# Keeping all of x resident in SBUF, with the expert weights laid over its early strips, and the loads, constants and waits that go with it

A Trainium2 kernel in raw Bass, reviewed for correctness before it was run.

## The reference

~~~python
import numpy as np
import jax
import jax.numpy as jnp
def _softmax(x, axis=-1):
    return jax.nn.softmax(x, axis=axis)
def _gelu(x):
    return jax.nn.gelu(x, approximate=True)
def _silu(x):
    return jax.nn.silu(x)
def _sigmoid(x):
    return jax.nn.sigmoid(x)
def _layernorm(x, axis=-1, eps=1e-5):
    m = jnp.mean(x, axis=axis, keepdims=True)
    v = jnp.var(x, axis=axis, keepdims=True)
    return (x - m) / jnp.sqrt(v + eps)
def _scatter_add(tgt, idx, src, axis=0):
    return tgt.at[idx].add(src)
def _segment_sum(src, seg, n):
    return jax.ops.segment_sum(src, seg, n)
kernel_name = 'mk_adj_ffn_d1_adj_256_29fe9d'
def setup_inputs(seed: int = 0):
    np.random.seed(seed)
    _w = jnp.asarray
    def _rec_inputs():
        import jax
        import jax.numpy as jnp
        _gk = jax.random.key(seed)
        x = -0.0005207 + 1.001 * jax.random.normal(jax.random.fold_in(_gk, 1), (8192, 256), jnp.float32)
        _a = jax.random.bernoulli(jax.random.fold_in(_gk, 2), 0.000488281, (8192, 8192))
        adj = _a.astype(jnp.int32)
        return x, adj
    x, adj = _rec_inputs()
    def _L0_gnn_setup():
        import jax, jax.numpy as jnp
        import numpy as np
        ALPHA = 0.2
        MASK_VAL = -9000000000000000.0
        key = jax.random.key(seed)
        k1, k2, k3, k4 = jax.random.split(key, 4)
        N, Fin, Fout = (8192, 256, 256)
        h = jax.random.normal(k1, (N, Fin), dtype=jnp.float32)
        adj = jax.random.randint(k2, (N, N), 0, 2, dtype=jnp.int32)
        W = jax.random.normal(k3, (Fin, Fout), dtype=jnp.float32) * 0.06
        a = jax.random.normal(k4, (2 * Fout, 1), dtype=jnp.float32) * 0.06
        return {'h': h, 'adj': adj, 'W': W, 'a': a}
    _L0_gnn_all = _L0_gnn_setup()
    _L0_gnn_in = {k: v for k, v in _L0_gnn_all.items() if k in ('W', 'a', )}
    del _L0_gnn_all
    def _L0_ffn_setup():
        import jax, jax.numpy as jnp
        import numpy as np
        B, K, D = (512, 16, 256)
        E = 32
        H = int(D * 0.25)
        key = jax.random.key(seed)
        ks = jax.random.split(key, 7)
        d_rs = D ** (-0.5)
        h_rs = H ** (-0.5)
        x = jax.random.normal(ks[0], (B, K, D), dtype=jnp.float32)
        router_w = jax.random.uniform(ks[1], (E, D), jnp.float32, -d_rs, d_rs)
        router_b = jax.random.uniform(ks[2], (E,), jnp.float32, -d_rs, d_rs)
        W1 = jax.random.uniform(ks[3], (E, D, H), jnp.float32, -h_rs, h_rs)
        b1 = jax.random.uniform(ks[4], (E, H), jnp.float32, -h_rs, h_rs)
        W2 = jax.random.uniform(ks[5], (E, H, D), jnp.float32, -d_rs, d_rs)
        b2 = jax.random.uniform(ks[6], (E, D), jnp.float32, -d_rs, d_rs)
        return {'x': x, 'router_w': router_w, 'router_b': router_b, 'W1': W1, 'b1': b1, 'W2': W2, 'b2': b2}
    _L0_ffn_all = _L0_ffn_setup()
    _L0_ffn_in = {k: v for k, v in _L0_ffn_all.items() if k in ('router_w', 'router_b', 'W1', 'b1', 'W2', 'b2', )}
    del _L0_ffn_all
    return {
        "x": x,
        "adj": adj,
        "L0_gnn_W": _L0_gnn_in["W"],
        "L0_gnn_a": _L0_gnn_in["a"],
        "L0_ffn_router_w": _L0_ffn_in["router_w"],
        "L0_ffn_router_b": _L0_ffn_in["router_b"],
        "L0_ffn_W1": _L0_ffn_in["W1"],
        "L0_ffn_b1": _L0_ffn_in["b1"],
        "L0_ffn_W2": _L0_ffn_in["W2"],
        "L0_ffn_b2": _L0_ffn_in["b2"],
    }
def reference(x, adj, L0_gnn_W, L0_gnn_a, L0_ffn_router_w, L0_ffn_router_b, L0_ffn_W1, L0_ffn_b1, L0_ffn_W2, L0_ffn_b2):
    import jax
    import jax.numpy as jnp
    def _L0_gnn_ref(h, adj, W, a):
        import jax, jax.numpy as jnp
        import numpy as np
        ALPHA = 0.2
        MASK_VAL = -9000000000000000.0
        Fout = W.shape[1]
        Wh = h @ W
        a1, a2 = (a[:Fout, 0], a[Fout:, 0])
        e = (Wh @ a1)[:, None] + (Wh @ a2)[None, :]
        e = jnp.where(e > 0, e, ALPHA * e)
        e = jnp.where(adj > 0, e, MASK_VAL)
        attention = jax.nn.softmax(e, axis=1)
        h_prime = attention @ Wh
        return jax.nn.elu(h_prime)
    def _L0_ffn_ref(x, router_w, router_b, W1, b1, W2, b2):
        import jax, jax.numpy as jnp
        import numpy as np
        B, K, D = (512, 16, 256)
        E = 32
        H = int(D * 0.25)
        xf = x.reshape(-1, D)
        logits = xf @ router_w.T + router_b
        idx = jnp.argmax(logits, axis=-1)
        w1t = jnp.take(W1, idx, axis=0)
        h = jnp.einsum('nd,ndh->nh', xf, w1t) + jnp.take(b1, idx, axis=0)
        h = jax.nn.relu(h)
        w2t = jnp.take(W2, idx, axis=0)
        out = jnp.einsum('nh,nhd->nd', h, w2t) + jnp.take(b2, idx, axis=0)
        out = jax.nn.relu(out)
        return out.reshape(x.shape)
    x = x + _L0_gnn_ref(_layernorm(x, axis=-1), adj, L0_gnn_W, L0_gnn_a)
    x = x + _L0_ffn_ref((_layernorm(x, axis=-1))[None], L0_ffn_router_w, L0_ffn_router_b, L0_ffn_W1, L0_ffn_b1, L0_ffn_W2, L0_ffn_b2)[0]
    return x
_drawn_inputs = setup_inputs
def setup_inputs(seed=0):
    import zlib
    import numpy as np
    out = dict(_drawn_inputs(seed))
    spreads = {}
    factors = {'L0_ffn_b1': 6.415}
    for name, (base, spread) in spreads.items():
        noise = np.random.default_rng([zlib.crc32(name.encode()), seed]).standard_normal(out[name].shape)
        drawn = base * np.exp(spread * noise) if base else spread * noise
        out[name] = jnp.asarray(drawn.astype(out[name].dtype))
    for name, factor in factors.items():
        out[name] = (out[name] * factor).astype(out[name].dtype)
    return out
~~~

## The kernel before

This version passed the check below.

Parts that the change does not touch are left out, as marked.

~~~python
import concourse.bass as bass
from concourse import mybir
from collections import namedtuple
from contextlib import ExitStack
P = 128
D = 256
DH = D // P
E = 32
H = 64
ROW = 260
Q = 4
TOP = 8
K = 16
KD = 5
KT = K - KD
GATHERS = KD + 1
RING = 12
STORES = 3
TAIL = 3
FOLD = 8
GROUP = 8
EPS = 1e-5
ALPHA = 0.2
MASK_VAL = -9000000000000000.0
NO_TOKEN = 1.0e6
Does = namedtuple("Does", "ahead search decode attend fetch prepare load post place")
def gat_moe(nc, x, adj, gW, ga, rw, rb, W1, b1, W2, b2, out, table, region):
    f32, i32, u32 = mybir.dt.float32, mybir.dt.int32, mybir.dt.uint32
    bf16, f8 = mybir.dt.bfloat16, mybir.dt.float8e4
    ALU, ACT, AX = mybir.AluOpType, mybir.ActivationFunctionType, mybir.AxisListType
    N = x.shape[0]
    NS = N // P
    NG = NS // GROUP
    LAG = NG // 2
    C = N // Q
    WORDS = C // FOLD
    CAND = K * FOLD
    UNIT = 4096
    NONE_WORD = 2.75 - 2 ** FOLD
    SPAN = N + 2 * P
    BLOCKS = NS + E - 1
    NULL_ROW = E // 2 * SPAN
    assert RING % STORES == 0 and RING % 2 == 0 and TAIL % STORES == 0 and 2 * GROUP >= GROUP + GATHERS and BLOCKS // RING <= E and LAG % 2 == 0 and NS % (2 * GROUP) == 0 and NS >= LAG + 4 and 3 * RING <= BLOCKS <= P
    ctx = ExitStack()
    with ctx:
        def sb(name, shape, dt=f32):
            return ctx.enter_context(nc.sbuf_tensor(name, shape, dt))
        def ps(name, shape, dt=f32):
            return ctx.enter_context(nc.psum_tensor(name, shape, dt))
        def sem(name):
            return ctx.enter_context(nc.semaphore(name))
# ... lines 52 to 72 left out
        part_no = sb("part_no", [P, 1])
        pad_row = sb("pad_row", [P, ROW])
        w_aug = sb("w_aug", [P, DH, D + 2])
        w_raw = sb("w_raw", [P, DH, D])
        w_t = sb("w_t", [P, DH, D])
        a_sb = sb("a_sb", [P, DH, 2])
        rw_sb = sb("rw_sb", [E, D])
        rw_t = sb("rw_t", [P, DH, E])
        rb_sb = sb("rb_sb", [P, E])
        w1_sb = sb("w1_sb", [P, E, DH * H + 1])
        w2_sb = sb("w2_sb", [P, E, D])
        w1_flat = w1_sb[:, :, :].rearrange("p e n -> p (e n)")
        xg = [w1_flat[:, i * GROUP * D:(i + 1) * GROUP * D].rearrange("p (r d) -> p r d", r=GROUP) for i in range(2)]
        st = sb("st", [P, GROUP, 6])
        mv = sb("mv", [P, GROUP, 2])
        ve = sb("ve", [P, GROUP])
        rs = sb("rs", [P, GROUP])
        xn = [sb(f"xn{i}", [P, D]) for i in range(2)]
        xT = [sb(f"xT{i}", [P, DH, P]) for i in range(2)]
        xmean = sb("xmean", [P, DH])
        mean_sb = sb("mean_sb", [1, ROW])
        s1 = sb("s1", [P, NS])
# ... lines 95 to 124 left out
        G = [G_all[:, i * GROUP:i * GROUP + GATHERS, :] for i in range(2)]
        sc = sb("sc", [P, K])
        pen = sb("pen", [P, K])
        ee = sb("ee", [P, K])
        mx = sb("mx", [P, 1])
        nmx = sb("nmx", [P, 1])
        pr = sb("pr", [P, K])
        den = sb("den", [P, 1])
        rden = [sb(f"rden{i}", [P, 1]) for i in range(2)]
        diag = sb("diag", [P, 8, P])
        table_rows_sb = [G_all[:, i * GROUP:(i + 1) * GROUP, :] for i in range(2)]
        xr = [sb(f"xr{i}", [P, D]) for i in range(2)]
        hh = sb("hh", [P, D])
        um = sb("um", [P, D])
        ex = sb("ex", [P, D])
        el = sb("el", [P, D])
        st2 = sb("st2", [P, 6])
        ve2 = sb("ve2", [P, 1])
        x1 = [sb(f"x1{i}", [P, ROW]) for i in range(2)]
        xn2 = sb("xn2", [P, D])
        xT2 = sb("xT2", [P, DH, P])
# ... lines 146 to 164 left out
        steps_i = sb("steps_i", [1, 2], i32)
        scores = raw_all[:, :].bitcast(f32)
        adj_block = sb("adj_block", [P, P], i32)
        dsum = sb("dsum", [P, NS])
        dacc = sb("dacc", [P, D])
        flagm = sb("flagm", [P, 2])
        flagc = sb("flagc", [P, 2])
        flag_i = sb("flag_i", [1, 2], i32)
        xb = [sb(f"xb{i}", [P, ROW]) for i in range(RING)]
        xnb = [sb(f"xnb{i}", [P, D]) for i in range(2)]
        xTb = [sb(f"xTb{i}", [P, DH, P]) for i in range(2)]
        w1_b = [sb(f"w1_b{i}", [P, H + P]) for i in range(2)]
        hT = [sb(f"hT{i}", [P, P]) for i in range(2)]
        yb = [sb(f"yb{i}", [P, D]) for i in range(STORES)]
        tok = [sb(f"tok{i}", [P, 1], u32) for i in range(STORES)]
        psF = [ps(f"psF{i}", [P, 512]) for i in range(2)]
        psW = [ps(f"psW{i}", [P, 512]) for i in range(2)]
        psO = [ps(f"psO{i}", [P, 512]) for i in range(2)]
        psT = ps("psT", [P, 512])
# ... lines 184 to 246 left out
        d_pe = sem("d_pe")
        d_a = sem("d_a")
        v_plan = sem("v_plan")
        pe_plan = sem("pe_plan")
        pad_out = sem("pad_out")
        xb_in = [sem(f"xb_in{i}") for i in range(RING)]
        v_xb = sem("v_xb")
        pe_xb = sem("pe_xb")
        a_xb = sem("a_xb")
        w2_zero = sem("w2_zero")
        a_w1 = sem("a_w1")
        pe_h = sem("pe_h")
        a_hT = sem("a_hT")
        pe_y = sem("pe_y")
        v_y = sem("v_y")
        y_out = [sem(f"y_out{i}") for i in range(STORES)]
        VP = 8
        VE = 9
        VD = 12
        VS = 5
        VT = 4
        def groups(eng, step):
            for g in range(NG):
                step(g, g % 2, g // 2, g > 0, g + 1 < NG)
        def does(u):
            return Does(ahead=u + LAG + 1 < NS, search=u + LAG < NS, decode=u + LAG - 1 < NS, attend=u < NS, fetch=u + 1 < NS, prepare=u + 2 < NS, load=0 <= u < NS,
                        post=1 <= u < NS + 1, place=2 <= u < NS + 2)
        def rounds(eng, step):
            def peeled(u0, u1):
                for u in range(u0, u1):
                    step(u, u % 2, does(u))
            def loop(u0, u1):
                if u1 > u0:
                    with eng.Fori(u0 // 2, u1 // 2) as i:
                        for par in range(2):
# ... lines 282 to 289 left out
        DV_A = 7
        DV_STRIP = NS * DV_A + 2 + NS * 2 + 1
        PLAN_ROWS = 24
        PLAN_STEPS = PLAN_ROWS + 7
        TURNS = BLOCKS // RING
# ... lines 295 to 308 left out
            with eng.If(steps > TURNS * RING):
                for i in range(TURNS * RING, BLOCKS + TAIL):
                    step(i, i % RING, i // RING)
            return steps
        block = ctx.enter_context(nc.Block())
        @block.sync
        def _(sp):
            sp.dma_start(w_raw[:, :, :], gW.rearrange("(h p) n -> p h n", p=P)).then_inc(const_in, 16)
            def load_group(g, par, i):
                sp.wait_ge(v_xn, g * GROUP + GROUP)
                sp.nop(nofuse=True)
                sp.dma_start(xg[par][:, :, :],
                             x[bass.ds(g * GROUP * P, GROUP * P), :].rearrange("(r p) d -> p r d", p=P)
                             ).then_inc(xg_in[par], 16)
            def load_strip(t, quarters=range(Q)):
                for q in quarters:
                    sp.wait_ge(a_sg, t * Q + q + 1)
                    sp.nop(nofuse=True)
                    sp.dma_start(raw[q], adj[bass.ds(t * P, P), q * C:(q + 1) * C]).then_inc(raw_in[q], 16)
            def load_x(v, par):
                sp.wait_ge(v_post, v * VP + 3)
                sp.nop(nofuse=True)
                sp.dma_start(xr[par][:, :], x[bass.ds(v * P, P), :]).then_inc(xr_in[par], 16)
            def group(g, par, i, behind, ahead):
                load_group(g, par, i)
                load_strip(i, range(2 * par, 2 * par + 2))
            groups(sp, group)
            load_strip(LAG)
            def load_weights(part):
                if part == 0:
                    sp.wait_ge(v_xn, NS + 2 * GROUP)
                    sp.nop(nofuse=True)
                    sp.wait_ge(w2_zero, 1)
                    sp.nop(nofuse=True)
                    sp.dma_start(w2_sb[H:H + 1, :, :], b2.rearrange("(o e) n -> o e n", o=1)).then_inc(ffn_in, 16)
                    with nc.allow_non_contiguous_dma(reason="a small matrix, transposed"):
                        sp.dma_start(w1_sb[0:H, :, DH * H], b1.rearrange("e n -> n e")).then_inc(ffn_in, 16)
                quarter = E // LAG
                e = part * quarter
                sp.dma_start(w2_sb[0:H, e:e + quarter, :], W2[e:e + quarter].rearrange("e k n -> k e n")).then_inc(ffn_in, 16)
                for h in range(DH):
                    sp.dma_start(w1_sb[:, e:e + quarter, h * H:(h + 1) * H],
                                 W1[e:e + quarter, h * P:(h + 1) * P, :].rearrange("e p n -> p e n")).then_inc(ffn_in, 16)
            def load_pads(part):
                for e in range(part * E // LAG, (part + 1) * E // LAG):
                    at = e // 2 * SPAN + e % 2 * (SPAN - P)
                    sp.dma_start(region[at:at + P, :], pad_row[:, :]).then_inc(pad_out, 16)
            def step(u, par, do):
                if do.ahead:
                    load_strip(u + LAG + 1)
                if do.load:
                    load_x(u, par)
                if isinstance(u, int) and NS - LAG <= u < NS:
                    load_weights(u - NS + LAG)
                    load_pads(u - NS + LAG)
            rounds(sp, step)
            sp.wait_ge(v_flag, 6)
            sp.nop(nofuse=True)
            flag = sp.value_load(flag_i[0:1, 0:1], min_val=0, max_val=4 * P)
            with sp.If(flag > 0):
                def dense(t, par):
# ... lines 370 to 374 left out
                        sp.nop(nofuse=True)
                    with sp.Fori(0, NS) as b:
                        sp.wait_ge(d_v, t * DV_STRIP + NS * DV_A + 2 + b * 2 + 1)
                        sp.nop(nofuse=True)
                        sp.dma_start(G[0][:, 0, :], table[bass.ds(b * P, P), :]).then_inc(d_wh, 16)
                        sp.wait_ge(d_wh, (t * NS + b) * 16 + 16)
                        sp.nop(nofuse=True)
                    sp.wait_ge(v_post, (t + NS) * VP + 3)
                    sp.nop(nofuse=True)
                    sp.dma_start(xr[par][:, :], x[bass.ds(t * P, P), :]).then_inc(xr_in[par], 16)
                dense_strips(sp, dense)
                sp.wait_ge(sc_out[0], 16 * NS)
                sp.nop(nofuse=True)
                sp.wait_ge(sc_out[1], 16 * NS)
                sp.nop(nofuse=True)
            sp.wait_ge(v_plan, PLAN_STEPS)
            sp.nop(nofuse=True)
            sp.wait_ge(pad_out, 16 * E)
            sp.nop(nofuse=True)
# ... lines 394 to 399 left out
            def load_block(b, r, turn):
                row = sp.value_load(plan_i[0:1, bass.ds(b, 1)], min_val=0, max_val=NULL_ROW)
                sp.wait_ge(v_y, b + 1)
                sp.nop(nofuse=True)
                sp.dma_start(xb[r][:, :], region[bass.ds(row, P), :]).then_inc(xb_in[r], 16)
            blocks_loop(sp, [(load_block, 0)])
        @block.gpsimd
        def _(pool):
            pool.memset(ones_f[:, :], 1.0).then_inc(consts, 1)
            pool.memset(ones_b[:, :], 1.0).then_inc(consts, 1)
            pool.memset(ident[:, :], 0.0).then_inc(consts, 1)
            pool.memset(minus_half[:, :], -0.5).then_inc(consts, 1)
            pool.wait_ge(consts, 4)
# ... lines 413 to 443 left out
            for par in range(2):
                pool.dma_start(table[N:N + 1, par * (ROW // 2):(par + 1) * (ROW // 2)],
                               pad_row[0:1, 0:ROW // 2]).then_inc(tab_out[par], 16)
            def inverse_stds(g):
                pool.wait_ge(v_var, g + 1)
                pool.nop(nofuse=True)
                pool.tensor_tensor(rs[:, :], ve[:, :], minus_half[:, :], ALU.pow).then_inc(pl_rs, 1)
            inverse_stds(0)
            pool.dma_start(region[NULL_ROW:NULL_ROW + P, :], pad_row[:, :]).then_inc(null_out, 16)
            pool.wait_ge(pl_rs, 1)
            pool.nop(nofuse=True)
            pool.memset(w2_sb[H:P, :, :], 0.0).then_inc(w2_zero, 1)
            pool.wait_ge(w2_zero, 1)
            pool.nop(nofuse=True)
            last_row = pool.to_reg(N - 1)
            mean_row = pool.to_reg(N)
            last_region_row = pool.to_reg(NULL_ROW - 1)
            def group(g, par, i, behind, ahead):
                if ahead:
                    inverse_stds(g + 1)
                pool.wait_ge(v_wh, g * GROUP + GROUP + 2)
                pool.nop(nofuse=True)
                pool.dma_start(table[bass.ds(g * GROUP * P, GROUP * P), :].rearrange("(r p) d -> p r d", p=P),
# ... lines 467 to 479 left out
            def gather(par, k0, k1, done):
                for k in range(k0, k1):
                    pool.indirect_dma_start(
                        out=G[par][:, k, :], out_offset=None, in_=table[:, :],
                        in_offset=bass.IndirectOffsetOnAxis(ap=idx[par][:, k:k + 1], axis=0),
                        bounds_check=mean_row if k == 0 else last_row, oob_is_err=False).then_inc(done[par], 16)
            def gather_waits(u, par):
                pool.wait_ge(v_idx, u + 1)
# ... lines 488 to 490 left out
            def inverse_std(w, par):
                pool.wait_ge(v_post, w * VP + 2 * VP + 6)
                pool.nop(nofuse=True)
                pool.tensor_tensor(x1[par][:, D + 1:D + 2], ve2[:, :], minus_half[:, 0:1], ALU.pow).then_inc(pl_rs2, 1)
            def scatter(w, par):
                pool.wait_ge(v_place, w * VE + VE + VE)
# ... lines 497 to 544 left out
        def _(act):
# ... lines 546 to 640 left out
            def hidden(b, r, turn):
                act.wait_ge(pe_h, b + 1)
                act.wait_ge(a_w1, b + 1)
                act.activation(hT[r % 2][0:H, :], psH[r % 2][0:H, 0:P], ACT.Relu,
                               bias=w1_b[r % 2][0:H, DH * H:DH * H + 1]).then_inc(a_hT, 1)
            act.wait_ge(ffn_in, 16 * (2 + 3 * LAG))
            act.wait_ge(v_plan, PLAN_STEPS)
            blocks_loop(act, [(copy_xT, 1), (hidden, 2), (copy_w1, 0)])
        @block.vector
        def _(v):
# ... lines 651 to 663 left out
            v.memset(most_words[:, :], NONE_WORD).then_inc(v_const, 1)
            v.memset(pad_row[:, 0:D + 2], 0.0)
            v.memset(pad_row[:, D + 2:ROW], NO_TOKEN)
            v.memset(pen[:, :], 0.0)
            for i in range(3):
                v.memset(cum[i][:, :], 0.0)
            v.memset(mean_sb[:, :], 0.0)
            for par in range(2):
                v.memset(x1[par][:, :], 0.0)
                v.memset(hT[par][:, :], 1.0)
                v.memset(w1_b[par][:, :], 0.0)
            v.memset(w1_sb[:, E - 1, DH * H:DH * H + 1], 0.0)
            v.memset(slot_s[:, :], 0.0).then_inc(v_const, 1)
            v.memset(G_all[:, :, :], 0.0)
            v.wait_ge(consts, 19)
            v.tensor_copy(count[:, :], region_base[:, :]).then_inc(v_const, 1)
            for j in range(FOLD):
                v.tensor_scalar(fold_w[:, j, :], ident[:, :], float(1 << j), None, ALU.mult, saturate=False)
            for k in range(2):
                v.tensor_scalar(word_no[0:P // 2, :, k * half:(k + 1) * half],
                                slot_no[0:P // 2, 0:half].unsqueeze(1).to_broadcast([P // 2, Q, half]),
                                float(k * half), 1.0 / UNIT, ALU.add, ALU.mult).then_inc(v_fold_w, 1)
            for h in range(DH):
                v.wait_ge(pe_w, h + 1)
                v.tensor_copy(w_t[:, h, :], psT[:, 0:D]).then_inc(v_w, 1)
            for h in range(DH):
                v.tensor_copy(w_aug[:, h, 0:D], w_raw[:, h, :]).then_inc(v_w, 1)
            for h in range(DH):
                v.wait_ge(pe_w, DH + 1)
                v.tensor_copy(w_aug[:, h, D:D + 2], psL[:, 2 * h:2 * h + 2]).then_inc(v_w, 1)
            v.wait_ge(pe_w, DH + 2)
            v.tensor_copy(rw_t[:, :, :], psW[0][:, 0:DH * E].rearrange("p (h e) -> p h e", h=DH)).then_inc(v_w, 1)
            def search(t, q):
                v.wait_ge(pe_fold, t * 2 + q // 2 + 5)
                if q == 0 and (not isinstance(t, int) or t):
# ... lines 699 to 705 left out
            def merge_rest(t):
                v.wait_ge(v_dec, t * VD + 1)
                v.nop(nofuse=True)
                v.match_replace(rest_word[:, :], word16[:, 0:TOP], top_word[:, :, :].rearrange("p q n -> p (q n)"),
                                -float(2 ** FOLD)).then_inc(v_dec, 1)
            def merge_second(t):
                v.wait_ge(v_dec, t * VD + 2)
# ... lines 713 to 746 left out
            def decode_second(t):
                at = t * VD
                v.wait_ge(v_dec, at + 10)
                v.nop(nofuse=True)
                v.max(key16[:, TOP:K], key2[:, :]).then_inc(v_dec, 1)
            def decode_keep(t):
                at = t * VD
                v.wait_ge(v_dec, at + 11)
                v.tensor_copy(keys[:, bass.ds(t, 1), :], key16[:, :].unsqueeze(1)).then_inc(v_dec, 1)
            def group_stats(g, par, i, r):
                if r == 0:
                    v.wait_ge(xg_in[par], i * 16 + 16)
                    v.nop(nofuse=True)
                v.bn_stats(st[:, r, :], xg[par][:, r, :]).then_inc(v_st, 1)
            def group_variances(g):
                v.wait_ge(v_st, g * 2 * GROUP + GROUP)
                v.nop(nofuse=True)
                for r in range(GROUP):
                    v.bn_aggr(mv[:, r, :], st[:, r, :]).then_inc(v_st, 1)
                v.wait_ge(v_st, g * 2 * GROUP + 2 * GROUP)
                v.tensor_scalar(ve[:, :], mv[:, :, 1], EPS, None, ALU.add).then_inc(v_var, 1)
            def normalise(g, par, r):
                s = g * GROUP + r
                if r == 0:
                    v.wait_ge(pl_rs, g + 1)
                v.wait_ge(pe_xT, s + 1)
                if s >= 2:
                    v.wait_ge(pe_sum, s - 1)
                v.tensor_scalar(xn[r % 2][:, :], xg[par][:, r, :], mv[:, r, 0:1], rs[:, r:r + 1],
                                ALU.subtract, ALU.mult).then_inc(v_xn, 1)
            def table_rows(g, par, i, r):
                v.wait_ge(pe_wh, g * GROUP + r + 1 + 2)
                if r == 0:
                    v.wait_ge(tab_out[par], i * 16 + 16)
                v.tensor_copy(table_rows_sb[par][:, r, 0:D + 2], psW[r % 2][:, 0:D + 2]).then_inc(v_wh, 1)
            def prepare(g, par, i, behind, ahead):
                next_i = i if par == 0 else i + 1
                for r in range(GROUP):
# ... lines 785 to 858 left out
            def slot_scores(u, par, i16):
                v.wait_ge(gat[par], i16)
                v.wait_ge(pe_row_s, u)
                v.tensor_scalar(slot_s[:, :], slot_col[par][:, :], G[par][:, KD, D:D + 1], None, ALU.mult).then_inc(v_slot_s, 1)
            def penalties(u):
                v.tensor_scalar(pen[:, 1:K], keys[:, bass.ds(u, 1), 1:K].rearrange("p o k -> p (o k)"), 0.0,
                                MASK_VAL / ALPHA, ALU.is_equal, ALU.mult).then_inc(v_sm, 1)
            def softmax(u, par):
                at = u * VS
# ... lines 868 to 878 left out
            def row_weights(u, par):
# ... lines 880 to 883 left out
                v.tensor_tensor(diag[:, 0:KD, :], ident[:, :].unsqueeze(1).to_broadcast([P, KD, P]),
                                pr[:, 0:KD].unsqueeze(2).to_broadcast([P, KD, P]), ALU.mult).then_inc(v_diag, 1)
            def slot_weights(u, par):
                v.wait_ge(pe_slot_p, u + 1)
                v.tensor_tensor_reduce(out=slot_pick[:, :], in0=psW[1][:, 0:KT], in1=slot_col[par][:, :], scale=1.0,
                                       scalar=0.0, op0=ALU.mult, op1=ALU.add, accum_out=slot_p[:, :]).then_inc(v_diag, 1)
                v.wait_ge(v_diag, 3 * u + 2)
                v.tensor_scalar(diag[:, KD, :], to_row[par][:, :], slot_p[:, 0:1], None, ALU.mult).then_inc(v_diag, 1)
            def post_min(w):
                v.wait_ge(a_h, w + 3)
                v.tensor_scalar(um[:, :], hh[:, :], 0.0, None, ALU.min).then_inc(v_post, 1)
            def post_elu(w):
                v.wait_ge(a_ex, w + 1)
                v.scalar_tensor_tensor(out=el[:, :], in0=ex[:, :], scalar=-1.0, in1=hh[:, :],
                                       op0=ALU.add, op1=ALU.max).then_inc(v_post, 1)
            def post_x1(w, par, i16, stored=None):
                v.wait_ge(v_post, w * VP + 2 * VP + 2)
                v.wait_ge(xr_in[par], i16)
                if stored is not None:
                    v.wait_ge(sc_out[par], stored)
                v.tensor_tensor(x1[par][:, 0:D], el[:, :], xr[par][:, :], ALU.add).then_inc(v_post, 1)
            def post_stats(w, par):
                v.wait_ge(v_post, w * VP + 2 * VP + 3)
                v.bn_stats(st2[:, :], x1[par][:, 0:D]).then_inc(v_post, 1)
            def post_mean(w, par):
                v.wait_ge(v_post, w * VP + 2 * VP + 4)
                v.nop(nofuse=True)
                v.bn_aggr(x1[par][:, D:D + 2], st2[:, :]).then_inc(v_post, 1)
            def post_variance(w, par, strip):
                v.wait_ge(v_post, w * VP + 2 * VP + 5)
                v.tensor_scalar(ve2[:, :], x1[par][:, D + 1:D + 2], EPS, None, ALU.add).then_inc(v_post, 1)
                v.tensor_copy(x1[par][:, D + 2:D + 3], token_no[:, bass.ds(strip, 1)]).then_inc(v_post, 1)
            def post_norm(w, par):
                v.wait_ge(pl_rs2, w + 1)
                v.tensor_scalar(xn2[:, :], x1[par][:, 0:D], x1[par][:, D:D + 1], x1[par][:, D + 1:D + 2],
                                ALU.subtract, ALU.mult).then_inc(v_post, 1)
            def place_logits(w):
                v.wait_ge(pe_lg, w + 2)
                v.tensor_tensor(lg[:, :], psL[:, 0:E], rb_sb[:, :], ALU.add).then_inc(v_place, 1)
            def place_best(w):
                v.wait_ge(v_place, w * VE + VE + 1)
# ... lines 925 to 933 left out
            def place_one_hot(w):
                v.wait_ge(v_place, w * VE + VE + 4)
                v.scalar_tensor_tensor(out=oh[:, :], in0=expert_no[:, :], scalar=ef[:, 0:1], in1=direction[:, :],
                                       op0=ALU.is_equal, op1=ALU.mult).then_inc(v_place, 1)
            def place_ranks(w):
                v.wait_ge(pe_cum, w + 1)
# ... lines 940 to 944 left out
                                       op0=ALU.mult, op1=ALU.add, accum_out=posf[:, :]).then_inc(v_place, 1)
            def place_position(w, par):
                v.wait_ge(v_place, w * VE + VE + 8)
                v.scalar_tensor_tensor(out=posu[par][:, :], in0=posf[:, :], scalar=-1.0, in1=posf[:, :],
                                       op0=ALU.mult, op1=ALU.max).then_inc(v_place, 1)
            slots_of_rows(0, 0)
            indices(0, 0)
            rows_of_slots(0, 0)
            slots_of_rows(1, 1)
            def post_all(w, par, i16, strip):
                post_min(w)
                post_elu(w)
                post_x1(w, par, i16, i16 - 16)
                post_stats(w, par)
                post_mean(w, par)
                post_variance(w, par, strip)
                post_norm(w, par)
                place_logits(w)
                place_best(w)
                place_argmax(w)
                place_expert(w)
                place_one_hot(w)
# ... lines 967 to 969 left out
            def flag_parts():
                v.tensor_reduce(flagm[:, 0:1], keys[:, :, K - 1], AX.X, ALU.max).then_inc(v_flag, 1)
                v.tensor_reduce(flagm[:, 1:2], most_words[:, :], AX.X, ALU.max).then_inc(v_flag, 1)
                v.wait_ge(v_flag, 2)
                v.tensor_scalar(flagc[:, 0:1], flagm[:, 0:1], 0.0, None, ALU.is_gt).then_inc(v_flag, 1)
                v.tensor_scalar(flagc[:, 1:2], flagm[:, 1:2], NONE_WORD, None, ALU.is_gt).then_inc(v_flag, 1)
            def flag_sum():
                v.wait_ge(pe_flag, 1)
                v.tensor_reduce(most_tail[:, :], psW[0][0:1, P:P + NS], AX.X, ALU.max).then_inc(v_flag, 1)
                v.wait_ge(v_flag, 5)
                v.scalar_tensor_tensor(out=flag_i[0:1, 0:1], in0=most_tail[:, :], scalar=float(P), in1=psW[0][0:1, 2 * P:2 * P + 1],
                                       op0=ALU.is_gt, op1=ALU.add).then_inc(v_flag, 1)
            def half_up(u, par):
                return (u - par) * 8 + 16
            def half_done(w, par):
                return (w - par) * 8
            def step(u, par, do):
# ... lines 987 to 1005 left out
                    decode_columns(t - 1)
                    decode_keys(t - 1)
                if do.attend:
                    row_weights(u, par)
                if do.post:
                    post_elu(w)
                if do.decode:
                    decode_first(t - 1)
                if do.post:
                    post_x1(w, 1 - par, half_up(w, 1 - par), None if isinstance(w, int) and w < 2 else half_done(w, 1 - par))
                if do.attend:
                    slot_weights(u, par)
                if do.decode:
                    decode_rest(t - 1)
                if do.post:
                    post_stats(w, 1 - par)
                if do.decode:
                    decode_second(t - 1)
                if do.post:
# ... lines 1025 to 1057 left out
            with v.If(flag > 0):
# ... lines 1059 to 1061 left out
                def dense(t, par):
                    A = t * DV_STRIP + 1
                    with v.Fori(0, NS) as b:
                        at = A + b * DV_A
                        v.tensor_scalar(diag[:, 0, :], ident[:, :], s2[:, bass.ds(b, 1)], None, ALU.mult).then_inc(d_v, 1)
                        v.wait_ge(d_in, (t * NS + b) * 16 + 16)
                        v.tensor_scalar(diag[:, 2, :], adj_block[:, :], 0.0, None, ALU.is_gt).then_inc(d_v, 1)
                        v.wait_ge(d_v, at + 2)
                        v.wait_ge(d_pe, t * 3 * NS + b + 1)
                        v.tensor_scalar(diag[:, 3, :], psC[:, 0:P], s1[:, bass.ds(t, 1)], None, ALU.add).then_inc(d_v, 1)
                        v.tensor_scalar(diag[:, 4, :], diag[:, 2, :], -1.0, -MASK_VAL, ALU.add, ALU.mult).then_inc(d_v, 1)
                        v.wait_ge(d_v, at + 4)
# ... lines 1074 to 1085 left out
                    with v.Fori(0, NS) as b:
                        v.wait_ge(d_pe, t * 3 * NS + NS + b * 2 + 1)
                        v.tensor_copy(diag[:, 7, :], psT[:, 0:P]).then_inc(d_v, 1)
                        v.wait_ge(d_pe, t * 3 * NS + NS + b * 2 + 2)
                        v.tensor_tensor(dacc[:, :], dacc[:, :], psO[0][:, 0:D], ALU.add).then_inc(d_v, 1)
                    v.wait_ge(d_v, at + 2 + 2 * NS)
                    v.tensor_reduce(den[:, :], dsum[:, :], AX.X, ALU.add)
                    v.drain()
                    v.reciprocal(rden[0][:, :], den[:, :]).then_inc(d_v, 1)
                    post_all(t + NS, par, half_up(t, par) + 8 * NS, t)
                dense_strips(v, dense)
            n = 0
            def planned(ins):
                nonlocal n
                n += 1
                ins.then_inc(v_plan, 1)
                return n
            margin = E // 2
            sums = [c[:, margin:margin + E] for c in cum]
            nbf = sums[0]
            v.wait_ge(v_plan, planned(v.tensor_tensor(tokens[:, :], count[:, :], region_base[:, :], ALU.subtract)))
            v.wait_ge(v_plan, planned(v.tensor_tensor(tokens[:, :], tokens[:, :], direction[:, :], ALU.mult)))
            v.wait_ge(v_plan, planned(v.tensor_scalar(nbi[:, :], tokens[:, :], float(P - 1), None, ALU.add)))
            v.wait_ge(v_plan, planned(v.tensor_scalar(nbj[:, :], nbi[:, :], 7, None, ALU.arith_shift_right)))
            v.wait_ge(v_plan, planned(v.tensor_copy(nbf[:, :], nbj[:, :])))
            src = 0
            for shift in (1, 2, 4, 8, 16):
# ... lines 1113 to 1115 left out
                src = dst
            v.wait_ge(v_plan, planned(v.tensor_scalar(le[:, :], sums[src][:, :], part_no[:, 0:1], None, ALU.is_le)))
            v.wait_ge(v_plan, planned(v.tensor_reduce(plan[:, 0:1], le[:, :], AX.X, ALU.add)))
            def pick(col, row, of):
                v.wait_ge(v_plan, planned(v.tensor_tensor_reduce(out=le2[:, :], in0=row[:, :], in1=of[:, :], scale=1.0, scalar=0.0,
                                               op0=ALU.mult, op1=ALU.add, accum_out=plan[:, col:col + 1])))
            pick(1, le, nbf)
            v.wait_ge(v_plan, planned(v.tensor_scalar(plan[:, 2:3], plan[:, 1:2], part_no[:, 0:1], -float(P), ALU.subtract, ALU.mult)))
            v.wait_ge(v_plan, planned(v.tensor_scalar(le[:, :], expert_no[:, :], plan[:, 0:1], None, ALU.is_equal)))
            pick(3, le, direction)
            pick(4, le, first_block)
            v.wait_ge(v_plan, planned(v.scalar_tensor_tensor(out=lead[:, :], in0=nbf[:, :], scalar=float(P), in1=tokens[:, :],
                                                             op0=ALU.mult, op1=ALU.subtract)))
            pick(7, le, lead)
            v.wait_ge(v_plan, planned(v.tensor_tensor(plan[:, 2:3], plan[:, 2:3], plan[:, 7:8], ALU.subtract)))
            v.wait_ge(v_plan, planned(v.tensor_scalar(plan[:, 5:6], plan[:, 0:1], float(E), float(NULL_ROW), ALU.is_ge, ALU.mult)))
            v.wait_ge(v_plan, planned(v.tensor_tensor(plan[:, 2:3], plan[:, 2:3], plan[:, 3:4], ALU.mult)))
            v.wait_ge(v_plan, planned(v.tensor_tensor(plan[:, 4:5], plan[:, 4:5], plan[:, 5:6], ALU.add)))
# ... lines 1134 to 1161 left out
        def _(pe):
# ... lines 1163 to 1171 left out
            for fh in range(DH):
# ... lines 1173 to 1175 left out
                for kh in range(DH):
                    mm = pe.transpose(psT[:, kh * P:(kh + 1) * P], w_raw[:, kh, fh * P:(fh + 1) * P], ident[:, :])
                mm.then_inc(pe_w, 1)
            pe.wait_ge(v_w, DH)
            pe.nop(nofuse=True)
            for kh in range(DH):
                for fh in range(DH):
                    mm = pe.matmul(psL[:, 2 * kh:2 * kh + 2], w_t[:, fh, kh * P:(kh + 1) * P], a_sb[:, fh, :],
                                   start=(fh == 0), stop=(fh == DH - 1))
            mm.then_inc(pe_w, 1)
            for h in range(DH):
                mm = pe.transpose(psW[0][:, h * E:(h + 1) * E], rw_sb[:, h * P:(h + 1) * P], ident[0:E, 0:E])
            mm.then_inc(pe_w, 1)
            pe.wait_ge(v_w, 3 * DH)
            def transposes(s, r):
                pe.wait_ge(v_xn, s + 1 + 2 * GROUP)
                pe.wait_ge(a_xT, s + 1)
                pe.nop(nofuse=True)
                for h in range(DH):
                    mm = pe.transpose(psXn[r % 2][:, h * P:(h + 1) * P], xn[r % 2][:, h * P:(h + 1) * P], ident[:, :])
                mm.then_inc(pe_xT, 1)
                for h in range(DH):
                    mm = pe.matmul(psL[:, h:h + 1], xn[r % 2][:, h * P:(h + 1) * P], ones_f[:, 0:1], start=(s == 0 and h == 0), stop=(s == NS - 1 and h == DH - 1))
                mm.then_inc(pe_sum, 1)
            def table_rows(s, r):
                pe.wait_ge(a_xT, s + 3)
                pe.wait_ge(v_wh, s + 1)
                pe.nop(nofuse=True)
                for h in range(DH):
                    mm = pe.matmul(psW[r % 2][:, 0:D + 2], xT[r % 2][:, h, :], w_aug[:, h, :],
                                   start=(h == 0), stop=(h == DH - 1))
                mm.then_inc(pe_wh, 1)
            def fold(t, par, h):
                pe.wait_ge(a_sg, t * Q + 2 * h + 2 + Q)
# ... lines 1210 to 1212 left out
                for j in range(FOLD):
                    pe.matmul(words, fold_w[:, j, :], sg[par][:, 2 * h:2 * h + 2, j * WORDS:(j + 1) * WORDS],
                              start=(j == 0), stop=False)
                pe.matmul(words, share[:, :], word_no[:, 2 * h:2 * h + 2, :], start=False, stop=True).then_inc(pe_fold, 1)
            def group(g, par, i, behind, ahead):
                for r in range(GROUP):
                    transposes(g * GROUP + r, r)
# ... lines 1220 to 1228 left out
            for h in range(DH):
                mm = pe.matmul(psW[0][0:1, 0:D + 2], xmean[:, h:h + 1], w_aug[:, h, :],
                               start=(h == 0), stop=(h == DH - 1))
            mm.then_inc(pe_w, 1)
            pe.wait_ge(v_wh, NS + 3)
            def tail_ends(u):
# ... lines 1235 to 1359 left out
_INS = ["x", "adj", "L0_gnn_W", "L0_gnn_a", "L0_ffn_router_w", "L0_ffn_router_b",
        "L0_ffn_W1", "L0_ffn_b1", "L0_ffn_W2", "L0_ffn_b2"]
def kernel(**inputs):
# ... lines 1363 to 1367 left out
    for name in _INS:
        a = np.ascontiguousarray(inputs[name])
        arrays[f"in_{name}"] = a
        args.append(nc.dram_tensor(f"in_{name}", a.shape, mybir.dt.from_np(a.dtype), kind="ExternalInput").ap())
    N = arrays["in_x"].shape[0]
    args.append(nc.dram_tensor("out_x", (N, D), mybir.dt.float32, kind="ExternalOutput").ap())
    args.append(nc.dram_tensor("wh_table", (N + 1, ROW), mybir.dt.float32, kind="Internal").ap())
    args.append(nc.dram_tensor("regions", (E // 2 * (N + 2 * P) + P, ROW), mybir.dt.float32, kind="Internal").ap())
# ... lines 1376 to 1378 left out
~~~

## The change

The change loads x once into a resident `x_sb` and uses it for the first layernorm and for the residual add, so the second read of x from DRAM disappears. To pay for the space, `w1_sb` and `w2_sb` become views of the first strips of `x_sb`, loaded once those strips have had their residual add. The dense fallback borrows two `xb` buffers for its own x rows. The memset of the lower half of `w2_sb` goes away because `hT` now holds a one only on partition H and zeros below it.

~~~diff
--- before.py
+++ after.py
@@ -22,9 +22,9 @@
 EPS = 1e-5
 ALPHA = 0.2
 MASK_VAL = -9000000000000000.0
 NO_TOKEN = 1.0e6
-Does = namedtuple("Does", "ahead search decode attend fetch prepare load post place")
+Does = namedtuple("Does", "ahead search decode attend fetch prepare post place")
 def gat_moe(nc, x, adj, gW, ga, rw, rb, W1, b1, W2, b2, out, table, region):
     f32, i32, u32 = mybir.dt.float32, mybir.dt.int32, mybir.dt.uint32
     bf16, f8 = mybir.dt.bfloat16, mybir.dt.float8e4
     ALU, ACT, AX = mybir.AluOpType, mybir.ActivationFunctionType, mybir.AxisListType
@@ -78,12 +78,13 @@
         a_sb = sb("a_sb", [P, DH, 2])
         rw_sb = sb("rw_sb", [E, D])
         rw_t = sb("rw_t", [P, DH, E])
         rb_sb = sb("rb_sb", [P, E])
-        w1_sb = sb("w1_sb", [P, E, DH * H + 1])
-        w2_sb = sb("w2_sb", [P, E, D])
-        w1_flat = w1_sb[:, :, :].rearrange("p e n -> p (e n)")
-        xg = [w1_flat[:, i * GROUP * D:(i + 1) * GROUP * D].rearrange("p (r d) -> p r d", r=GROUP) for i in range(2)]
+        x_sb = sb("x_sb", [P, NS, D])
+        x_flat = x_sb[:, :, :].rearrange("p s d -> p (s d)")
+        w2_sb = x_flat[:, 0:E * D].rearrange("p (e n) -> p e n", e=E)
+        w1_sb = x_flat[:, E * D:E * D + E * (DH * H + 1)].rearrange("p (e n) -> p e n", e=E)
+        W_STRIP = (E * D + E * (DH * H + 1)) // D
         st = sb("st", [P, GROUP, 6])
         mv = sb("mv", [P, GROUP, 2])
         ve = sb("ve", [P, GROUP])
         rs = sb("rs", [P, GROUP])
@@ -132,9 +133,8 @@
         den = sb("den", [P, 1])
         rden = [sb(f"rden{i}", [P, 1]) for i in range(2)]
         diag = sb("diag", [P, 8, P])
         table_rows_sb = [G_all[:, i * GROUP:(i + 1) * GROUP, :] for i in range(2)]
-        xr = [sb(f"xr{i}", [P, D]) for i in range(2)]
         hh = sb("hh", [P, D])
         um = sb("um", [P, D])
         ex = sb("ex", [P, D])
         el = sb("el", [P, D])
@@ -170,8 +170,9 @@
         flagm = sb("flagm", [P, 2])
         flagc = sb("flagc", [P, 2])
         flag_i = sb("flag_i", [1, 2], i32)
         xb = [sb(f"xb{i}", [P, ROW]) for i in range(RING)]
+        xr = [xb[i][:, 0:D] for i in range(2)]
         xnb = [sb(f"xnb{i}", [P, D]) for i in range(2)]
         xTb = [sb(f"xTb{i}", [P, DH, P]) for i in range(2)]
         w1_b = [sb(f"w1_b{i}", [P, H + P]) for i in range(2)]
         hT = [sb(f"hT{i}", [P, P]) for i in range(2)]
@@ -252,9 +253,8 @@
         xb_in = [sem(f"xb_in{i}") for i in range(RING)]
         v_xb = sem("v_xb")
         pe_xb = sem("pe_xb")
         a_xb = sem("a_xb")
-        w2_zero = sem("w2_zero")
         a_w1 = sem("a_w1")
         pe_h = sem("pe_h")
         a_hT = sem("a_hT")
         pe_y = sem("pe_y")
@@ -268,9 +268,9 @@
         def groups(eng, step):
             for g in range(NG):
                 step(g, g % 2, g // 2, g > 0, g + 1 < NG)
         def does(u):
-            return Does(ahead=u + LAG + 1 < NS, search=u + LAG < NS, decode=u + LAG - 1 < NS, attend=u < NS, fetch=u + 1 < NS, prepare=u + 2 < NS, load=0 <= u < NS,
+            return Does(ahead=u + LAG + 1 < NS, search=u + LAG < NS, decode=u + LAG - 1 < NS, attend=u < NS, fetch=u + 1 < NS, prepare=u + 2 < NS,
                         post=1 <= u < NS + 1, place=2 <= u < NS + 2)
         def rounds(eng, step):
             def peeled(u0, u1):
                 for u in range(u0, u1):
@@ -314,32 +314,24 @@
         @block.sync
         def _(sp):
             sp.dma_start(w_raw[:, :, :], gW.rearrange("(h p) n -> p h n", p=P)).then_inc(const_in, 16)
             def load_group(g, par, i):
-                sp.wait_ge(v_xn, g * GROUP + GROUP)
-                sp.nop(nofuse=True)
-                sp.dma_start(xg[par][:, :, :],
+                sp.dma_start(x_sb[:, bass.ds(g * GROUP, GROUP), :],
                              x[bass.ds(g * GROUP * P, GROUP * P), :].rearrange("(r p) d -> p r d", p=P)
                              ).then_inc(xg_in[par], 16)
             def load_strip(t, quarters=range(Q)):
                 for q in quarters:
                     sp.wait_ge(a_sg, t * Q + q + 1)
                     sp.nop(nofuse=True)
                     sp.dma_start(raw[q], adj[bass.ds(t * P, P), q * C:(q + 1) * C]).then_inc(raw_in[q], 16)
-            def load_x(v, par):
-                sp.wait_ge(v_post, v * VP + 3)
-                sp.nop(nofuse=True)
-                sp.dma_start(xr[par][:, :], x[bass.ds(v * P, P), :]).then_inc(xr_in[par], 16)
             def group(g, par, i, behind, ahead):
                 load_group(g, par, i)
                 load_strip(i, range(2 * par, 2 * par + 2))
             groups(sp, group)
             load_strip(LAG)
             def load_weights(part):
                 if part == 0:
-                    sp.wait_ge(v_xn, NS + 2 * GROUP)
-                    sp.nop(nofuse=True)
-                    sp.wait_ge(w2_zero, 1)
+                    sp.wait_ge(v_post, W_STRIP * VP + 2 * VP + 3)
                     sp.nop(nofuse=True)
                     sp.dma_start(w2_sb[H:H + 1, :, :], b2.rearrange("(o e) n -> o e n", o=1)).then_inc(ffn_in, 16)
                     with nc.allow_non_contiguous_dma(reason="a small matrix, transposed"):
                         sp.dma_start(w1_sb[0:H, :, DH * H], b1.rearrange("e n -> n e")).then_inc(ffn_in, 16)
@@ -355,10 +347,8 @@
                     sp.dma_start(region[at:at + P, :], pad_row[:, :]).then_inc(pad_out, 16)
             def step(u, par, do):
                 if do.ahead:
                     load_strip(u + LAG + 1)
-                if do.load:
-                    load_x(u, par)
                 if isinstance(u, int) and NS - LAG <= u < NS:
                     load_weights(u - NS + LAG)
                     load_pads(u - NS + LAG)
             rounds(sp, step)
@@ -380,9 +370,9 @@
                         sp.wait_ge(d_wh, (t * NS + b) * 16 + 16)
                         sp.nop(nofuse=True)
                     sp.wait_ge(v_post, (t + NS) * VP + 3)
                     sp.nop(nofuse=True)
-                    sp.dma_start(xr[par][:, :], x[bass.ds(t * P, P), :]).then_inc(xr_in[par], 16)
+                    sp.dma_start(xr[par], x[bass.ds(t * P, P), :]).then_inc(xr_in[par], 16)
                 dense_strips(sp, dense)
                 sp.wait_ge(sc_out[0], 16 * NS)
                 sp.nop(nofuse=True)
                 sp.wait_ge(sc_out[1], 16 * NS)
@@ -449,13 +439,8 @@
                 pool.nop(nofuse=True)
                 pool.tensor_tensor(rs[:, :], ve[:, :], minus_half[:, :], ALU.pow).then_inc(pl_rs, 1)
             inverse_stds(0)
             pool.dma_start(region[NULL_ROW:NULL_ROW + P, :], pad_row[:, :]).then_inc(null_out, 16)
-            pool.wait_ge(pl_rs, 1)
-            pool.nop(nofuse=True)
-            pool.memset(w2_sb[H:P, :, :], 0.0).then_inc(w2_zero, 1)
-            pool.wait_ge(w2_zero, 1)
-            pool.nop(nofuse=True)
             last_row = pool.to_reg(N - 1)
             mean_row = pool.to_reg(N)
             last_region_row = pool.to_reg(NULL_ROW - 1)
             def group(g, par, i, behind, ahead):
@@ -669,14 +654,14 @@
                 v.memset(cum[i][:, :], 0.0)
             v.memset(mean_sb[:, :], 0.0)
             for par in range(2):
                 v.memset(x1[par][:, :], 0.0)
-                v.memset(hT[par][:, :], 1.0)
                 v.memset(w1_b[par][:, :], 0.0)
-            v.memset(w1_sb[:, E - 1, DH * H:DH * H + 1], 0.0)
             v.memset(slot_s[:, :], 0.0).then_inc(v_const, 1)
             v.memset(G_all[:, :, :], 0.0)
             v.wait_ge(consts, 19)
+            for par in range(2):
+                v.tensor_scalar(hT[par][H:P, :], part_no[H:P, 0:1].to_broadcast([P - H, P]), float(H), None, ALU.is_equal)
             v.tensor_copy(count[:, :], region_base[:, :]).then_inc(v_const, 1)
             for j in range(FOLD):
                 v.tensor_scalar(fold_w[:, j, :], ident[:, :], float(1 << j), None, ALU.mult, saturate=False)
             for k in range(2):
@@ -752,13 +737,15 @@
             def decode_keep(t):
                 at = t * VD
                 v.wait_ge(v_dec, at + 11)
                 v.tensor_copy(keys[:, bass.ds(t, 1), :], key16[:, :].unsqueeze(1)).then_inc(v_dec, 1)
+            def x_rows(s):
+                return x_sb[:, bass.ds(s, 1), :].rearrange("p o d -> p (o d)")
             def group_stats(g, par, i, r):
                 if r == 0:
                     v.wait_ge(xg_in[par], i * 16 + 16)
                     v.nop(nofuse=True)
-                v.bn_stats(st[:, r, :], xg[par][:, r, :]).then_inc(v_st, 1)
+                v.bn_stats(st[:, r, :], x_rows(g * GROUP + r)).then_inc(v_st, 1)
             def group_variances(g):
                 v.wait_ge(v_st, g * 2 * GROUP + GROUP)
                 v.nop(nofuse=True)
                 for r in range(GROUP):
@@ -771,9 +758,9 @@
                     v.wait_ge(pl_rs, g + 1)
                 v.wait_ge(pe_xT, s + 1)
                 if s >= 2:
                     v.wait_ge(pe_sum, s - 1)
-                v.tensor_scalar(xn[r % 2][:, :], xg[par][:, r, :], mv[:, r, 0:1], rs[:, r:r + 1],
+                v.tensor_scalar(xn[r % 2][:, :], x_rows(s), mv[:, r, 0:1], rs[:, r:r + 1],
                                 ALU.subtract, ALU.mult).then_inc(v_xn, 1)
             def table_rows(g, par, i, r):
                 v.wait_ge(pe_wh, g * GROUP + r + 1 + 2)
                 if r == 0:
@@ -895,14 +882,13 @@
             def post_elu(w):
                 v.wait_ge(a_ex, w + 1)
                 v.scalar_tensor_tensor(out=el[:, :], in0=ex[:, :], scalar=-1.0, in1=hh[:, :],
                                        op0=ALU.add, op1=ALU.max).then_inc(v_post, 1)
-            def post_x1(w, par, i16, stored=None):
+            def post_x1(w, par, rows, stored=None):
                 v.wait_ge(v_post, w * VP + 2 * VP + 2)
-                v.wait_ge(xr_in[par], i16)
                 if stored is not None:
                     v.wait_ge(sc_out[par], stored)
-                v.tensor_tensor(x1[par][:, 0:D], el[:, :], xr[par][:, :], ALU.add).then_inc(v_post, 1)
+                v.tensor_tensor(x1[par][:, 0:D], el[:, :], rows, ALU.add).then_inc(v_post, 1)
             def post_stats(w, par):
                 v.wait_ge(v_post, w * VP + 2 * VP + 3)
                 v.bn_stats(st2[:, :], x1[par][:, 0:D]).then_inc(v_post, 1)
             def post_mean(w, par):
@@ -950,12 +936,13 @@
             slots_of_rows(0, 0)
             indices(0, 0)
             rows_of_slots(0, 0)
             slots_of_rows(1, 1)
-            def post_all(w, par, i16, strip):
+            def post_all(w, par, loaded, stored, strip):
                 post_min(w)
                 post_elu(w)
-                post_x1(w, par, i16, i16 - 16)
+                v.wait_ge(xr_in[par], loaded)
+                post_x1(w, par, xr[par], stored)
                 post_stats(w, par)
                 post_mean(w, par)
                 post_variance(w, par, strip)
                 post_norm(w, par)
@@ -1011,9 +998,9 @@
                     post_elu(w)
                 if do.decode:
                     decode_first(t - 1)
                 if do.post:
-                    post_x1(w, 1 - par, half_up(w, 1 - par), None if isinstance(w, int) and w < 2 else half_done(w, 1 - par))
+                    post_x1(w, 1 - par, x_rows(w), None if isinstance(w, int) and w < 2 else half_done(w, 1 - par))
                 if do.attend:
                     slot_weights(u, par)
                 if do.decode:
                     decode_rest(t - 1)
@@ -1091,9 +1078,9 @@
                     v.wait_ge(d_v, at + 2 + 2 * NS)
                     v.tensor_reduce(den[:, :], dsum[:, :], AX.X, ALU.add)
                     v.drain()
                     v.reciprocal(rden[0][:, :], den[:, :]).then_inc(d_v, 1)
-                    post_all(t + NS, par, half_up(t, par) + 8 * NS, t)
+                    post_all(t + NS, par, half_up(t, par), half_done(t, par) + 8 * NS, t)
                 dense_strips(v, dense)
             n = 0
             def planned(ins):
                 nonlocal n
@@ -1193,10 +1180,13 @@
                 pe.nop(nofuse=True)
                 for h in range(DH):
                     mm = pe.transpose(psXn[r % 2][:, h * P:(h + 1) * P], xn[r % 2][:, h * P:(h + 1) * P], ident[:, :])
                 mm.then_inc(pe_xT, 1)
+                if s == 0:
+                    pe.matmul(psL[:, 0:DH], ident[:, :], pad_row[:, 0:DH], start=True, stop=False)
                 for h in range(DH):
-                    mm = pe.matmul(psL[:, h:h + 1], xn[r % 2][:, h * P:(h + 1) * P], ones_f[:, 0:1], start=(s == 0 and h == 0), stop=(s == NS - 1 and h == DH - 1))
+                    mm = pe.matmul(psL[:, h:h + 1], xn[r % 2][:, h * P:(h + 1) * P], ones_f[:, 0:1], start=False,
+                                   stop=(s == NS - 1 and h == DH - 1))
                 mm.then_inc(pe_sum, 1)
             def table_rows(s, r):
                 pe.wait_ge(a_xT, s + 3)
                 pe.wait_ge(v_wh, s + 1)
~~~

## The check

The check is the build for the chip, then a run in the instruction-level simulator with its race detector on. The run must end, and the outputs must be finite and agree with the reference within bounds. The ways it can end:

A. it passes
B. a data race: two accesses to the same memory (SBUF, PSUM or DRAM) that nothing orders, a PSUM bank conflict among them
C. a semaphore race: a wait that different increments can meet, or an increment or clear that is not ordered with a wait and can change what the wait sees
D. deadlock or hang: instructions wait on each other for ever, whether the build finds the cycle, the simulator stops, or the run times out
E. NaN or inf turns up in an output or on the way
F. wrong values: finite, but they differ from the reference by more than the check allows
G. a read of memory that was never written or still holds another tile's data, or an access out of bounds
H. the build refuses the kernel: no space, an operand or instruction that the hardware rules do not allow, or a check of the builder such as low-precision accumulation
I. the chip stops the program with an error

## The review, before the run

**x loads and `xg_in` (least trusted).** NS = 64, GROUP = 8 and NG = 8, so there are eight 1 MiB loads. They alternate between two semaphores: groups 0, 2, 4, 6 on `xg_in[0]` and 1, 3, 5, 7 on `xg_in[1]`.

The old `load_group` waited `v_xn >= g * GROUP + GROUP`. Given the 2*GROUP offset that PE's waits show, this meant group g-2 was already normalised. That wait protected the two-slot buffer. It also ensured that a semaphore never had two loads in flight.

The new `load_group` has no wait. `x_sb` has no slot to reuse, so the data needs none, but the semaphore still does. SP issues:
- x group 0 on `xg_in[0]`, then strip 0 quarters 0 and 1.
- x group 1 on `xg_in[1]`, then strip 0 quarters 2 and 3.
- x group 2 on `xg_in[0]`.

The only waits in between are `a_sg >= 1..4`. PE's fold waits for `t * Q + 2 * h + 2 + Q`, so `a_sg` starts with Q increments in hand. Those four waits therefore depend on no x load.

Groups 0 and 2 can both be in flight on `xg_in[0]`. DVE then runs `v.wait_ge(xg_in[par], i * 16 + 16)`, which is 16 for group 0. Some of group 2's increments can help to meet that wait while group 0's rows are still landing.

The Trainium skill's DMA page says completion is not FIFO per issuing engine, and asks for one semaphore per in-flight transfer. The kernel follows that rule with `raw_in[q]`, twelve `xb_in` and three `y_out`.

**Weights over x.** w2 takes 8192 floats and w1 4128, so the views end at float 12320. W_STRIP = 48, with 32 floats of strip 48 covered. `v_post >= 48*8 + 16 + 3` is exactly `post_x1(48)` complete. Later parts follow on SP in order. Strips 49 to 63 are never overwritten. SP reaches this at u = 60, while DVE needs only round 49, so there is no cycle.

**Bias row and stale rows.** `w2_sb[H+1:P]` keeps finite x values, and `hT` is zero there, so they add nothing. Row H is b2 times one. The b1 column on partitions H..P also keeps x. It reaches only output rows of psH that `hidden` does not read, so dropping the w1 memset is safe.

**`hT` constant.** `part_no` is fp32, and its use in the plan shows it is the partition number. The read stands after `consts >= 19`, though the line that fills it is not shown. Partitions 0:H are written by ACT before PE reads them under `a_hT`. Later `v_const` and `v_w` increments cover the DVE write.

**psL sums.** The zero matmul (`ident` by the zero part of `pad_row`) opens both columns with `start=True`. The 128 matmuls after it accumulate. `v_w >= 3 * DH` has already released psL, and `pad_row` is written before those increments.

**Residual add.** `x_rows(w)` uses the same dynamic slice and rearrange form as `keys`. Both inputs start at partition 0.

**Dense path.** `xr_in[par]` now counts only dense loads: `half_up(t, par)` gives 16, 32, and so on. `stored` is `half_done + 8*NS`, the same value as before. `xb` is refilled only after `v_plan`, behind the last `xr` read. At a mean of four neighbours per row this branch is unlikely to run.

**Space.** 65536 bytes come in and about 51328 go out, a net gain of roughly 14 KiB per partition. The visible tensors plus estimates for the hidden ones come to about 200 KiB of the 208 KiB usable. This is tight but plausible.

Numerics are otherwise unchanged. If the detector treats DMAs of one queue as FIFO, the version passes.

Chances: A 14%, B 7%, C 66%, D 1%, E 1%, F 3%, G 2%, H 5%, I 1%.

Forecast: C.

## The result

The version failed with a semaphore race.

~~~text
SemaphoreRace: DVE (I-3667) waits for semaphore $106 xg_in0 >= 16, which can be met by SP (I-53) (incremented it to 16) and also by SP (I-67) (incremented it to 32): on hardware the wait may pass after either.
~~~

## The repair

A later version passed the same check. Against the failing version:

~~~diff
--- before.py
+++ after.py
@@ -309,18 +309,20 @@
             with eng.If(steps > TURNS * RING):
                 for i in range(TURNS * RING, BLOCKS + TAIL):
                     step(i, i % RING, i // RING)
             return steps
         block = ctx.enter_context(nc.Block())
         @block.sync
         def _(sp):
             sp.dma_start(w_raw[:, :, :], gW.rearrange("(h p) n -> p h n", p=P)).then_inc(const_in, 16)
             def load_group(g, par, i):
+                sp.wait_ge(v_xn, g * GROUP + GROUP)
+                sp.nop(nofuse=True)
                 sp.dma_start(x_sb[:, bass.ds(g * GROUP, GROUP), :],
                              x[bass.ds(g * GROUP * P, GROUP * P), :].rearrange("(r p) d -> p r d", p=P)
                              ).then_inc(xg_in[par], 16)
             def load_strip(t, quarters=range(Q)):
                 for q in quarters:
                     sp.wait_ge(a_sg, t * Q + q + 1)
                     sp.nop(nofuse=True)
                     sp.dma_start(raw[q], adj[bass.ds(t * P, P), q * C:(q + 1) * C]).then_inc(raw_in[q], 16)
             def group(g, par, i, behind, ahead):
~~~

## Why

**What the change removed.** The earlier `load_group` began with `sp.wait_ge(v_xn, g * GROUP + GROUP)`. Its visible job was to protect the two-slot `xg` buffer. With a resident `x_sb` every group has its own rows, so the change dropped the wait. The semaphores were still shared: `.then_inc(xg_in[par], 16)` with `par = g % 2` puts groups 0, 2, 4 and 6 on `xg_in[0]`, and 1, 3, 5 and 7 on `xg_in[1]`.

**How the message comes about.** SP issues in this order:

1. x group 0 on `xg_in[0]`, then strip 0 quarters 0 and 1.
2. x group 1 on `xg_in[1]`, then strip 0 quarters 2 and 3.
3. x group 2 on `xg_in[0]`.

The only waits before step 3 are `sp.wait_ge(a_sg, t * Q + q + 1)`, for 1 to 4. PE's fold waits for `t * Q + 2 * h + 2 + Q`, which implies that `a_sg` starts at Q = 4. None of these waits needs any x load to be finished, or DVE to have read it.

DVE's wait for group 0 is `v.wait_ge(xg_in[par], i * 16 + 16)` with i = 0, that is `xg_in0 >= 16`. Group 0 is the first increment on that semaphore (to 16) and group 2 the second (to 32). These are the two values the tool lists for I-53 and I-67. Nothing orders the second after the wait, so either can meet it.

**The repair.** It restores the `v_xn` wait and the `nop` that follows SP's waits, and changes nothing else. PE's `v_xn >= s + 1 + 2 * GROUP` implies that `v_xn` starts at 16. Groups 0 and 1 therefore wait for 8 and 16, which need no normalise. Group 2 waits for 24, so eight normalises must have finished, which is all of group 0.

Normalising group 0 needs `pl_rs`, then `v_var`, then `v_st`, and so `bn_stats` after DVE's wait on `xg_in0`. Group 2's load is now issued only after that wait has passed. In general group g waits until group g-2 is normalised, so each semaphore has at most one load outstanding.

This is a cure: it adds the missing order. Its price is that x is prefetched no more than two groups ahead, as before the change. One semaphore per group would also remove the shared count and keep the free prefetch (not run).

**What is not involved.** The weight views over `x_sb`, `W_STRIP`, the `hT` constant, the zero matmul into `psL`, the residual add and the dense path stand unchanged in the version that passed.

**Not settled.** The tool stopped at one wait, so no run shows that `xg_in1` or later trips would be reported as well. The initial values of `a_sg` and `v_xn` are inferred from the waits.

## On a chip

It can do harm on a chip: the Trainium skill's DMA page says that when two DMAs in flight share a semaphore, the later one's early engine completions can fill the count, and it records stale partitions seen on trn2. Here `bn_stats` could then read rows of group 0 that have not landed. One SDMA engine would have to finish its share of five intervening 1 MiB transfers (four quarters of strip 0 and x group 1) and of x group 2 while another still lags on group 0, and nothing shown says how often that happens.

## The review in hindsight

The review was right. The deciding step was to ask what else the removed `v_xn` wait did, in the words "`x_sb` has no slot to reuse, so the data needs none, but the semaphore still does."

It then listed SP's issue order up to group 2 and checked that the `a_sg` waits in between need no x load. It named the exact wait, `i * 16 + 16`, equal to 16 for group 0, with groups 0 and 2 as the two sources. The tool's message gives the same semaphore and threshold, and its two increments, to 16 and to 32, fit those two loads. It put 66% on C and left some room for a detector that treats one queue as FIFO; the run closed that doubt. The repaired version passed with the other changed areas untouched, which agrees with its clearances; the dense path may not have run in that check, so the pass need not speak for it.

## What to carry to other kernels

When a buffer becomes resident and its reuse wait looks unnecessary, check whether that wait also kept a shared DMA semaphore down to one transfer in flight. List the issuing engine's order and confirm that each later DMA on that semaphore is issued only after the earlier wait on it has passed, or after the DMAs which that wait counts are known to have landed. Issue order on one queue does not provide this: the Trainium skill's DMA page asks for one semaphore per in-flight slot.
